# A change to a kernel

A Trainium2 kernel in Tile. Each change is traced through the code before it is run; then its result is given, and at the end why.

## The kernel

This version passes the check below. Parts that the changes do not touch are left out, as marked.

~~~python
from contextlib import ExitStack
import concourse.bass as bass
import concourse.tile as tile
from concourse import mybir
from concourse.masks import make_identity
from concourse._compat import with_exitstack
F32 = mybir.dt.float32
FR = mybir.dt.float32r
F16 = mybir.dt.float16
BF16 = mybir.dt.bfloat16
I32 = mybir.dt.int32
AF = mybir.ActivationFunctionType
OP = mybir.AluOpType
AX = mybir.AxisListType
P = 128
# ... lines 16 to 22 stand in the diff
    tc: tile.TileContext,
    x: bass.AP,
    src: bass.AP,
    dst: bass.AP,
    edge_weight: bass.AP,
    wencT: bass.AP,
    benc: bass.AP,
    wdecT: bass.AP,
    bdec: bass.AP,
    conv: bass.AP,
    linT: bass.AP,
    w1T: bass.AP,
    b1: bass.AP,
    out: bass.AP,
):
    nc = tc.nc
    N, D = x.shape
    E = src.shape[0]
    EMB = conv.shape[0]
    T = 125
    NT = N // T
    KD = D // P
    EC = EMB // T
    CH = 2 * T
    NCH = N // CH
    HALF = D // 2
    GS = 5
    NG = N // GS
    NB = NG // T
    GRAN = 8
    WIN = P
    NW = (E - WIN) // GRAN + 1
    NS = E // GRAN
    PB = 5
    APARTS = ((0, 4), (4, 4), (8, 2))
# ... lines 58 to 71 stand in the diff
            i = self.free.pop(0)
            t = mem.tile(shape, dtype, tag=f"{self.tag}{i}", name=name)
            self.of[name] = i
            return t
# ... lines 76 to 138 stand in the diff
            nc.vector.bn_stats(st[:, i, :], xt[:, i * HALF : (i + 1) * HALF])
        nc.vector.bn_aggr(mv, st)
    def scale_of(mv, rs):
        ve = small.tile([T, 1], F32, name="ve")
        nc.vector.tensor_scalar_add(ve, mv[:, 1:2], EPS)
        nc.gpsimd.tensor_tensor(rs[:, 0:1], ve, half_neg[:T, 0:1], op=OP.pow)
        nc.vector.scalar_tensor_tensor(
            rs[:, 1:2], mv[:, 0:1], -1.0, rs[:, 0:1], op0=OP.mult, op1=OP.mult
        )
    def transposed(hn, hT, lT, at):
        for q in range(2):
            p = ps_t.tile([P, 4, T], F32, tag="pt", name="pt")
            for k in range(4):
                kk = 4 * q + k
                nc.tensor.transpose(p[:, k, :], hn[:, kk * P : (kk + 1) * P], ident[:T, :T])
# ... lines 154 to 161 stand in the diff
                    start=(part == 0 and n == 0), stop=(part == 2 and n == len(terms) - 1),
                )
    edges = {}
    def edge_starts():
        smp = const.tile([T, NS // T], F32, name="smp")
        nc.vector.tensor_copy(smp, dsb[:, :, 0])
        ps = [ps_t.tile([P, 4, T], F32, tag="pt", name=f"pstart{b}") for b in range(NB)]
        nj = NS // T // 2
        for h in range(2):
            cmp = big.tile([T, nj, NG], BF16, f"cmp{h}")
            for j in range(nj):
                jj = h * nj + j
                nc.vector.tensor_scalar(
                    cmp[:, j, :], thr[:T], smp[:, jj : jj + 1], None, op0=OP.is_gt
                )
            for b in range(NB):
                for j in range(nj):
                    nc.tensor.matmul(
                        ps[b][:T, 0, 0:1], cmp[:, j, b * T : (b + 1) * T], ones_b[:T],
                        start=(h == 0 and j == 0), stop=(h == 1 and j == nj - 1),
                    )
            big.give(f"cmp{h}")
        sf = const.tile([T, NB], F32, name="sf")
        row = const.tile([T, NB], I32, name="row")
        for b in range(NB):
            nc.vector.tensor_scalar(
                sf[:, b : b + 1], ps[b][:T, 0, 0:1], -1.0, 0.0, op0=OP.add, op1=OP.max
            )
        nc.vector.tensor_scalar(row, sf, float(NW - 1), None, op0=OP.min)
        edges["row"] = row
    def edge_gather():
        row = edges["row"]
        ed = big.tile([T, NB, 3, WIN], F32, "ed")
        for b in range(NB):
            nc.gpsimd.indirect_dma_start(
                out=ed[:, b].rearrange("p f e -> p (f e)"), out_offset=None,
                in_=win.rearrange("r f e -> r (f e)"),
                in_offset=bass.IndirectOffsetOnAxis(ap=row[:, b : b + 1], axis=0),
            )
        wk = big.tile([T, 7, NB, WIN], F32, "wk")
        sf, df, dd, m, a, key, r = (wk[:, i] for i in range(7))
        f5 = mid.tile([T, NB, 5, WIN], BF16, "f5")
        nc.vector.tensor_copy(sf, ed[:, :, 0, :].bitcast(I32))
        nc.vector.tensor_copy(df, ed[:, :, 1, :].bitcast(I32))
        nc.vector.tensor_tensor(
            dd, df, base_f.unsqueeze(2).to_broadcast([T, NB, WIN]), op=OP.subtract
        )
        nc.vector.tensor_scalar(m, dd, 0.0, None, op0=OP.is_ge)
        hit = const.tile([T, 1], F32, name="hit")
        nc.vector.scalar_tensor_tensor(
# ... lines 212 to 218 stand in the diff
        nc.vector.scalar_tensor_tensor(f5[:, :, 0, :], a, -float(T), sf, op0=OP.mult, op1=OP.add)
        nc.vector.scalar_tensor_tensor(key, a, float(GS), dd, op0=OP.mult, op1=OP.add)
        nc.vector.scalar_tensor_tensor(key, key, 1.0, m, op0=OP.add, op1=OP.mult)
        nc.vector.tensor_scalar(f5[:, :, 1, :], key, -1.0, None, op0=OP.add)
        w = ed[:, :, 2, :]
        nc.vector.tensor_copy(f5[:, :, 2, :], w)
        nc.vector.tensor_sub(r, w, f5[:, :, 2, :])
# ... lines 226 to 233 stand in the diff
                nc.tensor.transpose(p[:, f, :T], f5[:, b, f, :], ident_b[:T, :T])
            gs = slice(b * T, (b + 1) * T)
            nc.vector.tensor_copy(eb[:, gs], p[:, 0, :T].unsqueeze(2).to_broadcast([P, T, 2]))
            nc.vector.tensor_copy(ek[:, gs], p[:, 1, :T].unsqueeze(2).to_broadcast([P, T, 2]))
            for q in range(3):
# ... lines 239 to 265 stand in the diff
        )
        nc.vector.tensor_tensor(
            pairs(mv[:, :, 1:4, :]),
# ... lines 269 to 274 stand in the diff
            nc.tensor.matmul(
                p[:, g, :], left, mv[:, g, 0:2, :].rearrange("p q m -> p (q m)"),
                start=True, stop=False,
# ... lines 278 to 295 stand in the diff
        )
# ... lines 297 to 343 stand in the diff
        n = rows - (extra is not None)
        shape = view.shape[1:]
        size = 1
        for s in shape:
            size *= s
# ... lines 349 to 355 stand in the diff
        nc.gpsimd.tensor_sub(w[:, 1, :size], f[:, :size], w[:, 0, :size])
        mid.give(f"{name}f")
        return w
    def load_square(ap, name):
        v = ap.rearrange("(k p) e -> p k e", p=T)
        ws = [load_split(T, v[:, 2 * j : 2 * j + 2, :], f"{name}{j}") for j in range(2)]
# ... lines 362 to 368 stand in the diff
            p = ps_acc.tile([P, 512], F32, tag="acc", name="plin")
            product(
                p[:T, :CH],
                [
                    ([lin(k, s)[:, es] for s in range(2)], [hT[c][:, s, k, :] for s in range(2)])
                    for k in range(EC)
# ... lines 375 to 381 stand in the diff
            ns = slice(i * T, (i + 1) * T)
            product(
                p[:T, :EMB],
                [
                    ([hT[c][:, s, k, ns] for s in range(2)], [cv(k, s) for s in range(2)])
                    for k in range(EC)
                ],
# ... lines 389 to 396 stand in the diff
            terms = []
            for (a0, n), t in zip(APARTS, A[c]):
                for a in range(n):
                    s_ = a0 + a
                    terms.append(
                        (
                            [h2[s_ // 2][:, s, s_ % 2, es] for s in range(2)],
                            [t[:, s, a, :] for s in range(2)],
                        )
# ... lines 406 to 474 stand in the diff
            p = ps_acc.tile([P, 512], F32, tag="acc", name="pdec")
            terms = []
            for k in range(EC):
                r = T + (k == 0)
                terms.append(
                    (
                        [aggT[c][:r, s, k, ns] for s in range(2)],
                        [wdec[k][:r, s, cs] for s in range(2)],
                    )
                )
            product(p[:T, :], terms)
# ... lines 486 to 563 stand in the diff
@with_exitstack
def tile_any_edges(
    ctx: ExitStack,
    tc: tile.TileContext,
    x: bass.AP,
    src: bass.AP,
    dst: bass.AP,
    edge_weight: bass.AP,
    wencT: bass.AP,
    benc: bass.AP,
    wdecT: bass.AP,
    bdec: bass.AP,
    conv: bass.AP,
    linT: bass.AP,
    w1T: bass.AP,
    b1: bass.AP,
    out: bass.AP,
):
    nc = tc.nc
    N, D = x.shape
    E = src.shape[0]
    EMB = conv.shape[0]
    NN = N * N
    NT = -(-N // P)
    KD = D // P
    EC = 4
    EP = EMB // EC
    HALF = D // 2
    NC = -(-E // P)
    node_tiles = [(t * P, min(P, N - t * P)) for t in range(NT)]
    node_chunks = [(t, node_tiles[t : t + 4]) for t in range(0, NT, 4)]
    const = ctx.enter_context(tc.tile_pool(name="const", bufs=1))
    small = ctx.enter_context(tc.tile_pool(name="small", bufs=3))
    dram = ctx.enter_context(tc.tile_pool(name="dram", bufs=1, space=bass.MemoryType.DRAM))
    ps_acc = ctx.enter_context(tc.tile_pool(name="ps_acc", bufs=4, space=bass.MemoryType.PSUM))
    ps_t = ctx.enter_context(tc.tile_pool(name="ps_t", bufs=2, space=bass.MemoryType.PSUM))
    ps_mm = ctx.enter_context(tc.tile_pool(name="ps_mm", bufs=2, space=bass.MemoryType.PSUM))
    tables = [dram.tile([NN + P, 2], F32, name=f"table{r}") for r in range(TABLES)]
    key_d = dram.tile([NC, P], F32, name="key_d")
    ident = const.tile([P, P], F32, name="ident")
    make_identity(nc, ident)
    eps = const.tile([P, 1], F32, name="eps")
    nc.vector.memset(eps, EPS)
    x1 = [const.tile([P, D], F32, name=f"x1_{t}") for t in range(NT)]
    hh = const.tile([P, EC * N + NT * EMB], F32, tag="hh", name="hh")
    hlT = hh[:EP, : EC * N].rearrange("p (c n) -> p c n", c=EC)
    h2 = hh[:, EC * N :].rearrange("p (t e) -> p t e", t=NT)
    wts = const.tile([P, KD * EMB + 2 * EC * EMB], F32, tag="wts", name="wts")
    wenc_sb = wts[:, : KD * EMB].rearrange("p (k e) -> p k e", k=KD)
    conv_sb = wts[:EP, KD * EMB : KD * EMB + EC * EMB].rearrange("p (k e) -> p k e", k=EC)
    lin_sb = wts[:EP, KD * EMB + EC * EMB :].rearrange("p (k e) -> p k e", k=EC)
    wdec_sb = const.tile([EP, EC, D], F32, name="wdec_sb")
    benc_sb = const.tile([EP, EC], F32, name="benc_sb")
    bias_d = const.tile([P, D], F32, tag="bias", name="bias_d")
    def layernorm_stats(t, pt, mv):
        st = small.tile([P, 2, 6], F32, name="st")
        for i in range(2):
            nc.vector.bn_stats(st[:pt, i, :], x1[t][:pt, i * HALF : (i + 1) * HALF])
        nc.vector.bn_aggr(mv, st[:pt])
    def layernorm_scale(n, m, mv, rs):
        nc.scalar.activation(rs[:n, :m, 0], mv[:n, :m, 1], AF.Sqrt, bias=eps[:n], scale=1.0)
        nc.vector.reciprocal(rs[:n, :m, 0], rs[:n, :m, 0])
        nc.vector.scalar_tensor_tensor(
            rs[:n, :m, 1], mv[:n, :m, 0], -1.0, rs[:n, :m, 0], op0=OP.mult, op1=OP.mult
        )
    with tc.tile_pool(name="first", bufs=2) as work, tc.tile_pool(name="edges", bufs=1) as ep:
        zeros = ep.tile([P, N], F32, name="zeros")
        nc.gpsimd.memset(zeros, 0.0)
        ndiff = ep.tile([P, P], I32, name="ndiff")
        nc.gpsimd.iota(ndiff, pattern=[[1, P]], base=0, channel_multiplier=-1)
        spare_i = ep.tile([P, 1], I32, name="spare_i")
        nc.gpsimd.iota(spare_i, pattern=[[0, 1]], base=NN, channel_multiplier=1)
        for r in range(TABLES):
            rows = tables[r][:NN, :].rearrange("(s d) c -> s (d c)", s=N)
            for t, (n0, pt) in enumerate(node_tiles):
                for i in range(2):
                    nc.scalar.dma_start(rows[n0 : n0 + pt, i * N : (i + 1) * N], zeros[:pt, :])
            nc.scalar.dma_start(tables[r][NN:, :], zeros[:, :2])
        full, tail = E // P, E % P
        keycol = ep.tile([P, NC], F32, name="keycol")
        for c0 in range(0, NC, P):
# ... lines 645 to 647 left out
            for what, arr in (("s", src), ("d", dst)):
                e = work.tile([P, P], I32, tag=f"edge_{what}", name=f"edge_{what}{c0}")
# ... lines 650 to 657 left out
                ids.append(e)
            key = work.tile([P, P], F32, name=f"key{c0}", tag="key")
            nc.vector.scalar_tensor_tensor(
                key[:n], ids[0][:n], float(N), ids[1][:n], op0=OP.mult, op1=OP.add
            )
            nc.sync.dma_start(key_d[c0 : c0 + n, :], key[:n])
            pk = ps_t.tile([P, 4, P], F32, tag="pt", name=f"pk{c0}")
            nc.tensor.transpose(pk[:, 0, :n], key[:n, :], ident[:n, :n])
            nc.vector.tensor_copy(keycol[:, c0 : c0 + n], pk[:, 0, :n])
        count_w = ep.tile([P, P], F32, name="count_w")
        nc.vector.tensor_scalar(count_w, ndiff, 0.0, EARLIER, op0=OP.is_lt, op1=OP.mult)
# ... lines 669 to 684 left out
        def scatter(b):
# ... lines 686 to 699 left out
            for w in sorted({w for _, w in chunks}, reverse=True):
                c = [c for c, v in chunks if v == w]
                j, cs = slice(c[0] - c0, c[-1] + 1 - c0), slice(c[0], c[-1] + 1)
# ... lines 703 to 718 left out
        for t, (n0, pt) in enumerate(node_tiles):
# ... lines 720 to 727 left out
        def edges(n):
# ... lines 729 to 734 left out
        mv = ep.tile([P, NT, 2], F32, name="mv1")
        nc.vector.memset(mv, 0.0)
        rs = ep.tile([P, NT, 2], F32, name="rs1")
        for t, (n0, pt) in enumerate(node_tiles):
# ... lines 739 to 742 left out
        hT = ep.tile([EP, EC, N], F32, name="hT")
        for c0, tiles in [(t, node_tiles[t : t + 2]) for t in range(0, NT, 2)]:
# ... lines 745 to 747 left out
            for i, (n0, pt) in enumerate(tiles):
                t = c0 + i
                hn = work.tile([P, D], F32, tag="hn", name=f"hn{t}")
# ... lines 751 to 754 left out
                for g in range(2):
                    p = ps_t.tile([P, 4, P], F32, tag="pt", name=f"pt{t}_{g}")
                    for k in range(4):
                        kk = 4 * g + k
# ... lines 759 to 764 left out
            for ec in range(EC):
                p = ps_acc.tile([P, 512], F32, tag="acc", name=f"ph{c0}_{ec}")
# ... lines 767 to 771 left out
                nc.scalar.activation(
                    hT[:, ec, m0 : m0 + nodes], p[:EP, :nodes], AF.Sigmoid,
                    bias=benc_sb[:, ec : ec + 1], scale=1.0,
                )
            for i, (n0, pt) in enumerate(tiles):
                p = ps_mm.tile([P, 512], F32, tag="mm", name=f"ph2_{c0 + i}")
# ... lines 778 to 784 left out
                p = ps_acc.tile([P, 512], F32, tag="acc", name=f"pl{c0}_{ec}")
# ... lines 786 to 795 left out
    bias_1 = const.tile([P, D], F32, tag="bias", name="bias_1")
    nc.sync.dma_start(bias_1, b1.partition_broadcast(P))
    second = ctx.enter_context(tc.tile_pool(name="second", bufs=1))
# ... lines 799 to 803 left out
    rs2 = second.tile([P, NT, 2], F32, name="rs2")
    for n, (t0, tiles) in enumerate(node_chunks):
        m0 = tiles[0][0]
        nodes = sum(pt for _, pt in tiles)
        acc = [ps_acc.tile([P, 512], F32, tag="acc", name=f"pa{n}_{ec}") for ec in range(EC)]
        for s, (s0, sp) in enumerate(node_tiles):
            parts = []
            for r in range(TABLES):
                raw = second.tile([P, 512, 2], F32, tag="raw", bufs=4, name=f"raw{n}_{s}_{r}")
                view = tables[r][:NN, :].rearrange("(s d) c -> s d c", s=N)
# ... lines 814 to 824 left out
            p = ps_t.tile([P, 4, P], F32, tag="pt", name=f"pc{n}_{s}")
# ... lines 826 to 834 left out
        aggT = second.tile([EP, EC, 512], F32, tag="aggT", name=f"aggT{n}")
        for ec in range(EC):
# ... lines 837 to 839 left out
        for i, (n0, pt) in enumerate(tiles):
            t = t0 + i
            for half in range(2):
                p = ps_mm.tile([P, 512], F32, tag="mm", name=f"pd{t}_{half}")
                cols = slice(half * HALF, (half + 1) * HALF)
# ... lines 845 to 854 left out
    dinv = second.tile([P, NT], F32, name="dinv")
    nc.vector.tensor_reduce(dinv, degp, AX.X, OP.add)
    nc.scalar.activation(dinv, dinv, AF.Sqrt, bias=1.0, scale=1.0)
    nc.vector.reciprocal(dinv, dinv)
    for t, (n0, pt) in enumerate(node_tiles):
        nc.vector.tensor_add(cT[:pt, t, n0 : n0 + pt], cT[:pt, t, n0 : n0 + pt], ident[:pt, :pt])
    g = const.tile([P, NT, D], F32, tag="hh", name="g")
    for t, (n0, pt) in enumerate(node_tiles):
        hn = second.tile([P, D], F32, tag="raw", bufs=4, name=f"hn2_{t}")
# ... lines 864 to 867 left out
        for q in range(2):
            p = ps_t.tile([P, 4, P], F32, tag="pt", name=f"pt2_{t}_{q}")
            for k in range(4):
                kk = 4 * q + k
# ... lines 872 to 875 left out
        for half in range(2):
            cols = slice(half * HALF, (half + 1) * HALF)
            p = ps_mm.tile([P, 512], F32, tag="mm", name=f"pg{t}_{half}")
# ... lines 879 to 885 left out
    for t, (n0, pt) in enumerate(node_tiles):
        o = second.tile([P, D], F32, tag="raw", bufs=4, name=f"o{t}")
        for half in range(2):
            cols = slice(half * HALF, (half + 1) * HALF)
            p = ps_acc.tile([P, 512], F32, tag="acc", name=f"po{t}_{half}")
# ... lines 891 to 900 left out
def kernel(x, src, dst, edge_weight, L0_gnn_wenc, L0_gnn_benc, L0_gnn_wdec, L0_gnn_bdec,
# ... lines 902 to 914 left out
    for name, a in ins.items():
        a = _np.ascontiguousarray(a)
        arrays[f"in_{name}_dram"] = a
        args.append(nc.dram_tensor(f"in_{name}_dram", a.shape, mybir.dt.from_np(a.dtype), kind="ExternalInput").ap())
    args.append(nc.dram_tensor("out_0_dram", tuple(x.shape), F32, kind="ExternalOutput").ap())
# ... lines 920 to 925 left out
~~~

## The check

Each version is built for the chip and then run in the instruction-level simulator with its race detector on. The run must end, and the outputs must be finite and agree with the reference within bounds. A version can fail by a data race, a semaphore race, a deadlock, NaN or inf, wrong values, a read of memory that it has not written, or a refusal by the build. The simulator fills memory that was never written with NaN and refuses most reads of bytes that still belong to an earlier tile. Tile gives a tile its slot at its first write; tiles of one tag take their slots in the order in which the code first writes them, while other ready work may be reordered; a deadlock over slots is found when the kernel is built.

## Change 1, to the kernel above

~~~diff
--- before.py
+++ after.py
@@ -16,7 +16,7 @@
 EPS = 1e-5
 MAGIC = 1.5 * 2.0**23
 N_BIG = 18
-N_MID = 9
+N_MID = 14
 @with_exitstack
 def kernel_body(
     ctx: ExitStack,
@@ -58,14 +58,13 @@
     const = ctx.enter_context(tc.tile_pool(name="const", bufs=1))
     mem = ctx.enter_context(tc.tile_pool(name="mem", bufs=1))
     small = ctx.enter_context(tc.tile_pool(name="small", bufs=4))
-    oh = ctx.enter_context(tc.tile_pool(name="oh", bufs=2))
     dram = ctx.enter_context(tc.tile_pool(name="dram", bufs=1, space=bass.MemoryType.DRAM))
     ps_acc = ctx.enter_context(tc.tile_pool(name="ps_acc", bufs=4, space=bass.MemoryType.PSUM))
     ps_t = ctx.enter_context(tc.tile_pool(name="ps_t", bufs=2, space=bass.MemoryType.PSUM))
     ps_oh = ctx.enter_context(tc.tile_pool(name="ps_oh", bufs=2, space=bass.MemoryType.PSUM))
     class Slots:
-        def __init__(self, tag, n, free_bytes):
-            self.tag, self.free_bytes = tag, free_bytes
+        def __init__(self, tag, n):
+            self.tag = tag
             self.free = list(range(n))
             self.of = {}
         def tile(self, shape, dtype, name):
@@ -76,63 +75,38 @@
         def give(self, *names):
             for name in names:
                 self.free.append(self.of.pop(name))
-    big = Slots("big", N_BIG, 8192)
-    mid = Slots("mid", N_MID, 4096)
+    big = Slots("big", N_BIG)
+    mid = Slots("mid", N_MID)
     win = dram.tile([NW, 3, WIN], F32, name="win")
     x1_d = dram.tile([N, D], F32, name="x1_d")
     c_d = dram.tile([NT, T, N], BF16, name="c_d")
+    dinv_d = dram.tile([N], F32, name="dinv_d")
+    def move(dst_, src_):
+        n = dst_.shape[0]
+        m = n - n % 16
+        nc.sync.dma_start(dst_[:m], src_[:m])
+        if m < n:
+            nc.sync.dma_start(dst_[m:], src_[m:])
     wenc = []
     wenc_v = wencT.rearrange("(k p) e -> p k e", p=P)
     xs = {}
     def load_x(t):
         xs[t] = mid.tile([T, D], F32, f"x{t}")
-        nc.sync.dma_start(xs[t], x[t * T : (t + 1) * T, :])
+        move(xs[t], x[t * T : (t + 1) * T, :])
     def load_wenc(j):
         f = mid.tile([P, 2, EMB], F32, f"wencf{j}")
         nc.scalar.dma_start(f, wenc_v[:, 2 * j : 2 * j + 2, :])
         w = big.tile([P, 2, 2, EMB], FR, f"wenc{j}")
         nc.scalar.copy(w[:, 0], f)
-        nc.vector.tensor_sub(w[:, 1], f, w[:, 0])
+        (nc.vector if j % 2 == 0 else nc.gpsimd).tensor_sub(w[:, 1], f, w[:, 0])
         mid.give(f"wencf{j}")
         wenc.append(w)
-    dsb = const.tile([T, NS // T, GRAN], I32, name="dsb")
     load_x(0)
     load_x(1)
     ident = const.tile([P, P], F32, name="ident")
     make_identity(nc, ident)
-    ident_b = const.tile([P, P], BF16, name="ident_b")
-    nc.vector.tensor_copy(ident_b, ident)
-    for j in range(KD // 2):
-        load_wenc(j)
-    nc.sync.dma_start(dsb, dst.rearrange("(p j g) -> p j g", p=T, g=GRAN))
-    for i, a in enumerate((src, dst, edge_weight)):
-        v = bass.AP(a.tensor, a.offset, [[GRAN, NW], [1, WIN]])
-        if a.dtype != F32:
-            v = v.bitcast(F32)
-        nc.sync.dma_start(win[:, i, :], v)
-    benc_sb = const.tile([T, EC], F32, name="benc_sb")
-    nc.scalar.dma_start(benc_sb, benc)
     half_neg = const.tile([P, NT], F32, name="half_neg")
     nc.vector.memset(half_neg, -0.5)
-    ones_b = const.tile([P, 1], BF16, name="ones_b")
-    nc.vector.memset(ones_b, 1.0)
-    ones_f = const.tile([P, 1], F32, name="ones_f")
-    nc.vector.memset(ones_f, 1.0)
-    iota_i = const.tile([P, NG], I32, name="iota_i")
-    nc.gpsimd.iota(iota_i, pattern=[[GS, NG]], base=0, channel_multiplier=0)
-    thr = const.tile([P, NG], F16, name="thr")
-    nc.vector.tensor_copy(thr, iota_i)
-    iota_c = const.tile([P, P], I32, name="iota_c")
-    nc.gpsimd.iota(iota_c, pattern=[[1, P]], base=0, channel_multiplier=0)
-    cols = const.tile([P, P], BF16, name="cols")
-    nc.vector.tensor_copy(cols, iota_c)
-    base_i = const.tile([T, NB], I32, name="base_i")
-    nc.gpsimd.iota(base_i, pattern=[[GS * T, NB]], base=0, channel_multiplier=GS)
-    base_f = const.tile([T, NB], F32, name="base_f")
-    nc.vector.tensor_copy(base_f, base_i)
-    def pairs(ap):
-        names = "abcdef"[: len(ap.shape) - 1]
-        return ap.rearrange(f"{' '.join(names)} (y z) -> {' '.join(names)} y z", z=2)
     def stats(xt, mv):
         st = small.tile([T, 2, 6], F32, name="st")
         for i in range(2):
@@ -154,8 +128,59 @@
             ks = slice(4 * q, 4 * q + 4)
             nc.scalar.copy(hT[:, ks, at], p)
             nc.vector.tensor_sub(lT[:, ks, at], p, hT[:, ks, at])
+    hn = {}
+    def normed(c):
+        hi = big.tile([P, KD, CH], FR, f"hnh{c}")
+        lo = big.tile([P, KD, CH], FR, f"hnl{c}")
+        for i in range(2):
+            t = 2 * c + i
+            mv = small.tile([T, 2], F32, name="mv")
+            rs = small.tile([T, 2], F32, name="rs")
+            stats(xs[t], mv)
+            scale_of(mv, rs)
+            nc.scalar.activation(xs[t], xs[t], AF.Relu, bias=rs[:, 1:2], scale=rs[:, 0:1])
+            transposed(xs[t], hi, lo, slice(i * T, (i + 1) * T))
+            mid.give(f"x{t}")
+        hn[c] = (hi, lo)
+    for j in range(KD // 2):
+        load_wenc(j)
+    normed(0)
+    benc_sb = const.tile([T, EC], F32, name="benc_sb")
+    nc.sync.dma_start(benc_sb, benc)
+    dsb = const.tile([T, NS // T, GRAN], I32, name="dsb")
+    move(dsb, dst.rearrange("(p j g) -> p j g", p=T, g=GRAN))
+    load_x(2)
+    load_x(3)
+    for i, a in enumerate((src, dst, edge_weight)):
+        v = bass.AP(a.tensor, a.offset, [[GRAN, NW], [1, WIN]])
+        if a.dtype != F32:
+            v = v.bitcast(F32)
+        move(win[:, i, :], v)
+    ident_b = const.tile([P, P], BF16, name="ident_b")
+    nc.vector.tensor_copy(ident_b, ident)
+    ones_b = const.tile([P, 1], BF16, name="ones_b")
+    nc.vector.memset(ones_b, 1.0)
+    ones_f = const.tile([P, 1], F32, name="ones_f")
+    nc.vector.memset(ones_f, 1.0)
+    ints = mid.tile([P, 512], I32, "ints")
+    nc.gpsimd.iota(ints[:, :NG], pattern=[[GS, NG]], base=0, channel_multiplier=0)
+    thr = const.tile([P, NG], F16, name="thr")
+    nc.vector.tensor_copy(thr, ints[:, :NG])
+    nc.gpsimd.iota(ints[:, NG : NG + P], pattern=[[1, P]], base=0, channel_multiplier=0)
+    cols = const.tile([P, P], BF16, name="cols")
+    nc.vector.tensor_copy(cols, ints[:, NG : NG + P])
+    nc.gpsimd.iota(
+        ints[:T, NG + P : NG + P + NB], pattern=[[GS * T, NB]], base=0, channel_multiplier=GS
+    )
+    base_f = const.tile([T, NB], F32, name="base_f")
+    nc.vector.tensor_copy(base_f, ints[:T, NG + P : NG + P + NB])
+    mid.give("ints")
+    def pairs(ap):
+        names = "abcdef"[: len(ap.shape) - 1]
+        return ap.rearrange(f"{' '.join(names)} (y z) -> {' '.join(names)} y z", z=2)
+    PARTS = ((0, 0), (0, 1), (1, 0))
     def product(p, terms):
-        for part, (i, j) in enumerate(((0, 0), (0, 1), (1, 0))):
+        for part, (i, j) in enumerate(PARTS):
             for n, (left, right) in enumerate(terms):
                 nc.tensor.matmul(
                     p, left[i], right[j],
@@ -212,7 +237,6 @@
             m.rearrange("p b e -> p (b e)"), dd.rearrange("p b e -> p (b e)"), float(GS),
             m.rearrange("p b e -> p (b e)"), op0=OP.is_lt, op1=OP.mult, accum_out=hit,
         )
-        edges["hit"] = hit
         nc.vector.tensor_scalar(a, sf, 1.0 / T, -0.496, op0=OP.mult, op1=OP.add)
         nc.vector.tensor_scalar(a, a, MAGIC, None, op0=OP.add)
         nc.vector.tensor_scalar(a, a, -MAGIC, None, op0=OP.add)
@@ -226,8 +250,9 @@
         nc.vector.tensor_copy(f5[:, :, 3, :], r)
         nc.vector.tensor_sub(f5[:, :, 4, :], r, f5[:, :, 3, :])
         eb = const.tile([P, NG, 2], BF16, name="eb")
-        ek = const.tile([P, NG, 2], BF16, name="ek")
-        ew = const.tile([P, NG, 3, 2], BF16, name="ew")
+        ed4 = mid.tile([P, NG * 8], BF16, "ed4")
+        ek = ed4[:, : NG * 2].rearrange("p (g z) -> p g z", z=2)
+        ew = ed4[:, NG * 2 :].rearrange("p (g q z) -> p g q z", q=3, z=2)
         for b in range(NB):
             p = ps_t.tile([P, 5, T + 1], BF16, tag="pt", name=f"pe{b}")
             for f in range(5):
@@ -239,27 +264,29 @@
                 nc.vector.tensor_copy(
                     ew[:, gs, q], p[:, 2 + q, :T].unsqueeze(2).to_broadcast([P, T, 2])
                 )
-        edges.update(eb=eb, ek=ek, ew=ew)
+        hp = ps_t.tile([P, 4, T], F32, tag="pt", name="hp")
+        nc.tensor.matmul(hp[:1, 0, 0:1], hit, ones_f[:T], start=True, stop=True)
+        hit_i = const.tile([1, 1], I32, name="hit_i")
+        nc.vector.tensor_copy(hit_i, hp[:1, 0, 0:1])
+        edges.update(eb=eb, ek=ek, ew=ew, hit=hit_i)
         big.give("ed", "wk")
         mid.give("f5")
     A = {}
     C = {}
     degp = const.tile([T, NT, NT], F32, name="degp")
-    def begin_a(c):
-        A[c] = [big.tile([T, 2, n, CH], FR, f"A{c}_{i}") for i, (_, n) in enumerate(APARTS)]
-    def end_a(c):
-        big.give(*(f"A{c}_{i}" for i in range(len(APARTS))))
-    def adjacency(c, i):
-        g0 = (c * CH) // GS + i * PB
-        gs = slice(g0, g0 + PB)
-        M = GS * NT
+    M = GS * NT
+    STEPS = CH // (PB * GS)
+    built = []
+    def one_hots(n):
+        gs = slice(n * PB, (n + 1) * PB)
         eb, ek, ew = edges["eb"], edges["ek"], edges["ew"]
-        bo = oh.tile([P, PB, P], BF16, name="bo")
+        t = mid.tile([P, PB * (P + 4 * M)], BF16, f"oh{n}")
+        bo = t[:, : PB * P].rearrange("p (g b) -> p g b", g=PB)
+        mv = t[:, PB * P :].rearrange("p (g q m) -> p g q m", g=PB, q=4)
         nc.vector.tensor_tensor(
             pairs(bo), pairs(cols).unsqueeze(1).to_broadcast([P, PB, P // 2, 2]),
             eb[:, gs].unsqueeze(2).to_broadcast([P, PB, P // 2, 2]), op=OP.is_equal,
         )
-        mv = oh.tile([P, PB, 4, M], BF16, name="mv")
         nc.vector.tensor_tensor(
             pairs(mv[:, :, 0, :]), pairs(cols[:, :M]).unsqueeze(1).to_broadcast([P, PB, M // 2, 2]),
             ek[:, gs].unsqueeze(2).to_broadcast([P, PB, M // 2, 2]), op=OP.is_equal,
@@ -269,6 +296,12 @@
             pairs(mv[:, :, 0, :]).unsqueeze(2).to_broadcast([P, PB, 3, M // 2, 2]),
             ew[:, gs].unsqueeze(3).to_broadcast([P, PB, 3, M // 2, 2]), op=OP.mult,
         )
+        built.append((n, bo, mv))
+    def adjacency():
+        n, bo, mv = built.pop(0)
+        c, i = divmod(n, STEPS)
+        if i == 0:
+            A[c] = [big.tile([T, 2, m, CH], FR, f"A{c}_{q}") for q, (_, m) in enumerate(APARTS)]
         p = ps_oh.tile([P, PB, 2 * M], F32, name="poh")
         for g in range(PB):
             left = bo[:, g, :]
@@ -278,18 +311,17 @@
             )
             nc.tensor.matmul(p[:, g, M:], left, mv[:, g, 2, :], start=False, stop=False)
             nc.tensor.matmul(p[:, g, M:], left, mv[:, g, 3, :], start=False, stop=True)
+        mid.give(f"oh{n}")
         v = p[:T].rearrange("p g (w a d) -> p w a g d", w=2, d=GS)
         at = slice(i * PB * GS, (i + 1) * PB * GS)
-        for (a0, n), t in zip(APARTS, A[c]):
-            hi, lo = (
-                t[:, s, :, at].rearrange("p a (g d) -> p a g d", d=GS) for s in range(2)
-            )
-            nc.scalar.copy(hi, v[:, 1, a0 : a0 + n])
-            nc.vector.tensor_sub(lo, v[:, 1, a0 : a0 + n], hi)
+        for (a0, m), t in zip(APARTS, A[c]):
+            hi, lo = (t[:, s, :, at].rearrange("p a (g d) -> p a g d", d=GS) for s in range(2))
+            nc.scalar.copy(hi, v[:, 1, a0 : a0 + m])
+            nc.vector.tensor_sub(lo, v[:, 1, a0 : a0 + m], hi)
         per = T // (PB * GS)
-        j, k = divmod(c * (CH // (PB * GS)) + i, per)
+        j, k = divmod(n, per)
         if k == 0:
-            C[j] = oh.tile([T, NT, T], BF16, name="cnt")
+            C[j] = mid.tile([T, NT, T], BF16, f"cnt{j}")
         nc.scalar.copy(
             C[j][:, :, k * PB * GS : (k + 1) * PB * GS].rearrange("p a (g d) -> p a g d", d=GS),
             v[:, 0],
@@ -297,47 +329,55 @@
         if k == per - 1:
             nc.vector.tensor_add(C[j][:, j, :], C[j][:, j, :], ident_b[:T, :T])
             nc.vector.tensor_reduce(degp[:, :, j], C[j], AX.X, OP.add)
-            nc.sync.dma_start(c_d[:, :, j * T : (j + 1) * T].rearrange("a p d -> p a d"), C[j])
-    todo_a = [(c, i) for c in range(NCH) for i in range(CH // (PB * GS))]
-    def more_a(n):
-        for _ in range(n):
-            c, i = todo_a.pop(0)
-            if i == 0:
-                begin_a(c)
-            adjacency(c, i)
+            move(c_d[:, :, j * T : (j + 1) * T].rearrange("a p d -> p a d"), C[j])
+            mid.give(f"cnt{j}")
+    todo = list(range(NG // PB))
+    owed = [0.0]
+    def edge_work(n):
+        owed[0] += n
+        while owed[0] >= 1 - 1e-6 and (todo or built):
+            owed[0] -= 1
+            if todo:
+                one_hots(todo.pop(0))
+            if len(built) > 1 or not todo:
+                adjacency()
     hT = {}
-    def encode(c):
-        hi = big.tile([P, KD, CH], FR, f"hnh{c}")
-        lo = big.tile([P, KD, CH], FR, f"hnl{c}")
-        for i in range(2):
-            t = 2 * c + i
-            mv = small.tile([T, 2], F32, name="mv")
-            rs = small.tile([T, 2], F32, name="rs")
-            stats(xs[t], mv)
-            scale_of(mv, rs)
-            nc.scalar.activation(xs[t], xs[t], AF.Relu, bias=rs[:, 1:2], scale=rs[:, 0:1])
-            transposed(xs[t], hi, lo, slice(i * T, (i + 1) * T))
-            mid.give(f"x{t}")
-        h = big.tile([T, 2, EC, CH], FR, f"hT{c}")
-        hf = mid.tile([T, EC, CH], F32, f"hf{c}")
-        for ec in range(EC):
-            p = ps_acc.tile([P, 512], F32, tag="acc", name="penc")
-            es = slice(ec * T, (ec + 1) * T)
-            product(
-                p[:T, :CH],
-                [
-                    ([wenc[k // 2][:, s, k % 2, es] for s in range(2)], (hi[:, k, :], lo[:, k, :]))
-                    for k in range(KD)
-                ],
-            )
-            nc.scalar.activation(
-                hf[:, ec, :], p[:T, :CH], AF.Sigmoid, bias=benc_sb[:, ec : ec + 1], scale=1.0
-            )
-        nc.scalar.copy(h[:, 0], hf)
-        nc.vector.tensor_sub(h[:, 1], hf, h[:, 0])
-        hT[c] = h
+    def encoded(c, ec, p):
+        hf = mid.tile([T, CH], F32, f"hf{c}_{ec}")
+        nc.scalar.activation(
+            hf, p[:T, :CH], AF.Sigmoid, bias=benc_sb[:, ec : ec + 1], scale=1.0
+        )
+        nc.scalar.copy(hT[c][:, 0, ec, :], hf)
+        nc.vector.tensor_sub(hT[c][:, 1, ec, :], hf, hT[c][:, 0, ec, :])
+        mid.give(f"hf{c}_{ec}")
+    def encode(c, between):
+        hi, lo = hn[c]
+        hT[c] = big.tile([T, 2, EC, CH], FR, f"hT{c}")
+        def left(k, ec, s):
+            return wenc[k // 2][:, s, k % 2, ec * T : (ec + 1) * T]
+        if c == 0:
+            ps = [ps_acc.tile([P, 512], F32, tag="acc", name="penc") for _ in range(EC)]
+            for k in range(KD):
+                for ec in range(EC):
+                    for n, (i, j) in enumerate(PARTS):
+                        nc.tensor.matmul(
+                            ps[ec][:T, :CH], left(k, ec, i), (hi, lo)[j][:, k, :],
+                            start=(k == 0 and n == 0), stop=(k == KD - 1 and n == 2),
+                        )
+                if k == 3:
+                    between(0)
+            for ec in range(EC):
+                encoded(c, ec, ps[ec])
+        else:
+            for ec in range(EC):
+                p = ps_acc.tile([P, 512], F32, tag="acc", name="penc")
+                product(
+                    p[:T, :CH],
+                    [([left(k, ec, s) for s in range(2)], (hi[:, k, :], lo[:, k, :])) for k in range(KD)],
+                )
+                encoded(c, ec, p)
+                between(ec)
         big.give(f"hnh{c}", f"hnl{c}")
-        mid.give(f"hf{c}")
     def load_split(rows, view, name, extra=None):
         f = mid.tile([rows, 1024], F32, f"{name}f")
         w = big.tile([rows, 2, 1024], FR, name)
@@ -349,7 +389,7 @@
         fv = f[:n, :size]
         if len(shape) == 2:
             fv = fv.rearrange("p (a b) -> p a b", a=shape[0])
-        nc.sync.dma_start(fv, view)
+        move(fv, view)
         if extra is not None:
             nc.sync.dma_start(f[n:rows, :size], extra.rearrange("(a b) -> a b", a=1))
         nc.scalar.copy(w[:, 0, :size], f[:, :size])
@@ -362,7 +402,7 @@
         return lambda k, s: ws[k // 2][:, s, (k % 2) * EMB : (k % 2 + 1) * EMB]
     hl = {}
     h2 = {}
-    def linear(c, lin):
+    def linear(c, lin, between):
         hl[c] = mid.tile([T, EC, CH], F32, f"hl{c}")
         for ec in range(EC):
             es = slice(ec * T, (ec + 1) * T)
@@ -375,7 +415,8 @@
                 ],
             )
             nc.scalar.copy(hl[c][:, ec, :], p[:T, :CH])
-    def convolve(c, cv):
+            between()
+    def convolve(c, cv, between):
         h2[c] = big.tile([T, 2, 2, EMB], FR, f"h2_{c}")
         for i in range(2):
             p = ps_acc.tile([P, 512], F32, tag="acc", name="pconv")
@@ -389,8 +430,10 @@
             )
             nc.scalar.copy(h2[c][:, 0, i, :], p[:T, :EMB])
             nc.vector.tensor_sub(h2[c][:, 1, i, :], p[:T, :EMB], h2[c][:, 0, i, :])
+            between()
         big.give(f"hT{c}")
-    def aggregate(c):
+    aggT = {}
+    def aggregate(c, between):
         for ec in range(EC):
             es = slice(ec * T, (ec + 1) * T)
             p = ps_acc.tile([P, 512], F32, tag="acc", name="pagg")
@@ -406,69 +449,76 @@
                     )
             product(p[:T, :CH], terms)
             nc.vector.tensor_add(hl[c][:, ec, :], hl[c][:, ec, :], p[:T, :CH])
-        end_a(c)
-    edge_starts()
-    for c in range(NCH):
-        if c == 1:
-            edge_gather()
-        if c + 1 < NCH:
-            load_x(2 * c + 2)
-            load_x(2 * c + 3)
-        if c == 3:
-            lin = load_square(linT, "lin")
-        encode(c)
-        if c >= 3:
-            more_a(5)
-    big.give(*(f"wenc{j}" for j in range(KD // 2)))
-    cv = load_square(conv, "conv")
-    for c in range(NCH):
-        linear(c, lin)
-        more_a(2)
-    big.give("lin0", "lin1")
-    for c in range(NCH):
-        convolve(c, cv)
-        more_a(2)
-    big.give("conv0", "conv1")
-    wdec_v = wdecT.rearrange("(k p) e -> p k e", p=T)
-    wdec = [
-        load_split(T + (k == 0), wdec_v[:, k, :], f"wdec{k}", bdec if k == 0 else None)
-        for k in range(EC)
-    ]
-    w1_v = w1T.rearrange("(k p) e -> p k e", p=P)
-    w1 = []
-    aggT = {}
+            between()
+        big.give(*(f"A{c}_{i}" for i in range(len(APARTS))))
     def split_agg(c):
         a = big.tile([T + 1, 2, EC, CH], FR, f"agg{c}")
         nc.gpsimd.memset(a[96:, 0, 0, :].bitcast(F32), 1.0)
         nc.gpsimd.memset(a[96:, 1, 0, :].bitcast(F32), 0.0)
-        nc.scalar.copy(a[:T, 0], hl[c])
-        nc.vector.tensor_sub(a[:T, 1], hl[c], a[:T, 0])
+        for ec in range(EC):
+            nc.scalar.copy(a[:T, 0, ec], hl[c][:, ec])
+            nc.vector.tensor_sub(a[:T, 1, ec], hl[c][:, ec], a[:T, 0, ec])
         mid.give(f"hl{c}")
         aggT[c] = a
     for c in range(NCH):
-        aggregate(c)
-        if todo_a:
-            more_a(10)
-        if c >= 2:
-            for _ in range(2):
-                k = len(w1)
-                w1.append(load_split(P, w1_v[:, k, :], f"w1_{k}"))
-    big.give(*(f"h2_{c}" for c in range(NCH)))
-    while len(w1) < KD:
+        def between(ec):
+            if ec == 0 and c + 1 < NCH:
+                normed(c + 1)
+                if c + 2 < NCH:
+                    load_x(2 * c + 4)
+                    load_x(2 * c + 5)
+            if c == 0 and ec == 0:
+                edge_starts()
+            if c == 1 and ec == 1:
+                edge_gather()
+            if c >= 3:
+                edge_work(10 / 8)
+        encode(c, between)
+        if c == 3:
+            lin = load_square(linT, "lin")
+    big.give(*(f"wenc{j}" for j in range(KD // 2)))
+    cv = load_square(conv, "conv")
+    for c in range(NCH):
+        linear(c, lin, lambda: edge_work(0.5))
+    big.give("lin0", "lin1")
+    for c in range(NCH):
+        convolve(c, cv, lambda: edge_work(1))
+    big.give("conv0", "conv1")
+    wdec_v = wdecT.rearrange("(k p) e -> p k e", p=T)
+    wdec = []
+    def load_wdec():
+        k = len(wdec)
+        wdec.append(load_split(T + (k == 0), wdec_v[:, k, :], f"wdec{k}", bdec if k == 0 else None))
+    w1_v = w1T.rearrange("(k p) e -> p k e", p=P)
+    w1 = []
+    def load_w1():
         k = len(w1)
         w1.append(load_split(P, w1_v[:, k, :], f"w1_{k}"))
+    for c in range(NCH):
+        aggregate(c, lambda: edge_work(20 / 16))
+        if c >= 3:
+            load_wdec()
+            load_wdec()
+    big.give(*(f"h2_{c}" for c in range(NCH)))
     dinv = const.tile([T, NT], F32, name="dinv")
     deg = const.tile([T, NT], F32, name="deg")
     nc.vector.tensor_reduce(deg, degp, AX.X, OP.add)
     nc.gpsimd.tensor_tensor(dinv, deg, half_neg[:T], op=OP.pow)
+    nc.sync.dma_start(dinv_d.rearrange("(t p) -> p t", p=T), dinv)
     split_agg(0)
     rs2 = const.tile([T, NT, 2], F32, name="rs2")
+    y = []
+    load_x(0)
+    load_x(1)
     for t in range(NT):
         c, i = divmod(t, 2)
         if i == 0 and c + 1 < NCH:
             split_agg(c + 1)
+        if t + 2 < NT:
+            load_x(t + 2)
+        if 4 <= t < 6:
+            load_w1()
         ns = slice(i * T, (i + 1) * T)
-        load_x(t)
         xt = xs[t]
         for half in range(2):
             cs = slice(half * HALF, (half + 1) * HALF)
@@ -486,78 +536,123 @@
             nc.vector.tensor_add(xt[:, cs], xt[:, cs], p[:T, :])
         mv = small.tile([T, 2], F32, name="mv")
         stats(xt, mv)
+        move(x1_d[t * T : (t + 1) * T, :], xt)
         scale_of(mv, rs2[:, t, :])
         nc.vector.tensor_scalar(
             rs2[:, t, :], rs2[:, t, :], dinv[:, t : t + 1], None, op0=OP.mult
         )
-        nc.sync.dma_start(x1_d[t * T : (t + 1) * T, :], xt)
+        yf = mid.tile([T, D], F32, f"yf{t}")
+        nc.scalar.activation(yf, xt, AF.Relu, bias=rs2[:, t, 1:2], scale=rs2[:, t, 0:1])
         mid.give(f"x{t}")
+        yt = big.tile([T, 2, D], FR, f"y{t}")
+        nc.scalar.copy(yt[:, 0], yf)
+        nc.vector.tensor_sub(yt[:, 1], yf, yt[:, 0])
+        mid.give(f"yf{t}")
+        y.append(yt)
         if i == 1:
             big.give(f"agg{c}")
     big.give(*(f"wdec{k}" for k in range(EC)))
+    mid.give("ed4")
+    CPARTS = ((0, 4), (4, 4), (8, 2))
+    ct = {}
+    sc = const.tile([T, NT], F32, name="sc")
     b1_sb = mid.tile([T, D], F32, "b1")
     nc.sync.dma_start(b1_sb, b1.partition_broadcast(T))
-    g = []
-    for t in range(NT):
-        xt = mid.tile([T, D], F32, f"y{t}")
-        nc.sync.dma_start(xt, x1_d[t * T : (t + 1) * T, :])
-        nc.scalar.activation(xt, xt, AF.Relu, bias=rs2[:, t, 1:2], scale=rs2[:, t, 0:1])
-        hi = mid.tile([P, KD, T], FR, f"yh{t}")
-        lo = mid.tile([P, KD, T], FR, f"yl{t}")
-        transposed(xt, hi, lo, slice(0, T))
-        mid.give(f"y{t}")
-        tb = mid.tile([T, D], F32, f"tb{t}")
-        nc.gpsimd.tensor_scalar(tb, b1_sb, dinv[:, t : t + 1], None, op0=OP.mult)
-        gt = big.tile([T, 2, D], FR, f"g{t}")
-        for half in range(2):
+    dinv_b = [mid.tile([T, N // 2], F32, f"dinv_b{q}") for q in range(2)]
+    for q in range(2):
+        nc.sync.dma_start(
+            dinv_b[q], dinv_d[q * (N // 2) : (q + 1) * (N // 2)].partition_broadcast(T)
+        )
+    def counts(c):
+        ct[c] = [mid.tile([T, m, CH], FR, f"ct{c}_{q}") for q, (_, m) in enumerate(CPARTS)]
+        for i in range(2):
+            t = 2 * c + i
+            cr = mid.tile([T, N], BF16, f"cr{t}")
+            move(cr, c_d[t])
+            for k0, m in ((0, 4), (4, 4), (8, 2)):
+                p = ps_t.tile([P, 4, 2 * T], BF16, tag="pt", name="pct")
+                for k in range(m):
+                    kk = k0 + k
+                    nc.tensor.transpose(
+                        p[:T, k, :T], cr[:, kk * T : (kk + 1) * T], ident_b[:T, :T]
+                    )
+                nc.scalar.copy(ct[c][k0 // 4][:, :, i * T : (i + 1) * T], p[:T, :m, :T])
+            sp = small.tile([T, 2], F32, name="sp")
+            for q in range(2):
+                junk = mid.tile([T, N // 2], F32, f"junk{t}_{q}")
+                nc.vector.scalar_tensor_tensor(
+                    junk, cr[:, q * (N // 2) : (q + 1) * (N // 2)], 1.0, dinv_b[q],
+                    op0=OP.mult, op1=OP.mult, accum_out=sp[:, q : q + 1],
+                )
+                mid.give(f"junk{t}_{q}")
+            mid.give(f"cr{t}")
+            nc.vector.tensor_add(sc[:, t : t + 1], sp[:, 0:1], sp[:, 1:2])
+            nc.vector.tensor_scalar(
+                sc[:, t : t + 1], sc[:, t : t + 1], dinv[:, t : t + 1], None, op0=OP.mult
+            )
+    z = {}
+    def gathered(c):
+        z[c] = [mid.tile([P, 2, 2, CH], FR, f"z{c}_{q}") for q in range(KD // 2)]
+        groups = [list(range(4)), [4], [5], [6], [7]] if c == 0 else [[m] for m in range(KD)]
+        for ms in groups:
+            ps = [ps_acc.tile([P, 512], F32, tag="acc", name="pz") for _ in ms]
+            for k in range(NT):
+                for m, p in zip(ms, ps):
+                    for s in range(2):
+                        nc.tensor.matmul(
+                            p[:, :CH], y[k][:, s, m * P : (m + 1) * P], ct[c][k // 4][:, k % 4, :],
+                            start=(k == 0 and s == 0), stop=(k == NT - 1 and s == 1),
+                        )
+            for m, p in zip(ms, ps):
+                nc.scalar.copy(z[c][m // 2][:, 0, m % 2, :], p[:, :CH])
+                nc.vector.tensor_sub(
+                    z[c][m // 2][:, 1, m % 2, :], p[:, :CH], z[c][m // 2][:, 0, m % 2, :]
+                )
+        mid.give(*(f"ct{c}_{q}" for q in range(len(CPARTS))))
+    def finish(c):
+        tiles = [(2 * c + i, half) for i in range(2) for half in range(2)]
+        x1 = {}
+        for i in range(2):
+            t = 2 * c + i
+            x1[t] = mid.tile([T, D], F32, f"res{t}")
+            move(x1[t], x1_d[t * T : (t + 1) * T, :])
+            nc.vector.scalar_tensor_tensor(
+                x1[t], b1_sb, sc[:, t : t + 1], x1[t], op0=OP.mult, op1=OP.add
+            )
+        ps = {th: ps_acc.tile([P, 512], F32, tag="acc", name="pout") for th in tiles}
+        def mm(th, m, n):
+            t, half = th
+            i, j = PARTS[n]
+            nc.tensor.matmul(
+                ps[th][:T, :], z[c][m // 2][:, i, m % 2, (t % 2) * T : (t % 2 + 1) * T],
+                w1[m][:, j, half * HALF : (half + 1) * HALF],
+                start=(m == 0 and n == 0), stop=(m == KD - 1 and n == 2),
+            )
+        for m in range(KD // 2):
+            for th in tiles:
+                for n in range(3):
+                    mm(th, m, n)
+        for th in tiles:
+            t, half = th
+            for m in range(KD // 2, KD):
+                for n in range(3):
+                    mm(th, m, n)
             cs = slice(half * HALF, (half + 1) * HALF)
-            p = ps_acc.tile([P, 512], F32, tag="acc", name="pw1")
-            product(
-                p[:T, :],
-                [
-                    ((hi[:, k, :], lo[:, k, :]), [w1[k][:, s, cs] for s in range(2)])
-                    for k in range(KD)
-                ],
-            )
-            nc.vector.tensor_add(tb[:, cs], tb[:, cs], p[:T, :])
-            nc.scalar.copy(gt[:, 0, cs], tb[:, cs])
-            nc.vector.tensor_sub(gt[:, 1, cs], tb[:, cs], gt[:, 0, cs])
-        mid.give(f"yh{t}", f"yl{t}", f"tb{t}")
-        g.append(gt)
-    big.give(*(f"w1_{k}" for k in range(KD)))
-    for t in range(NT):
-        cr = mid.tile([T, N], BF16, f"cr{t}")
-        nc.sync.dma_start(cr, c_d[t])
-        ct = big.tile([T, NT, T], FR, f"ct{t}")
-        for q in range(2):
-            p = ps_t.tile([P, 5, T + 1], BF16, tag="pt", name="pct")
-            for k in range(5):
-                kk = 5 * q + k
-                nc.tensor.transpose(p[:T, k, :T], cr[:, kk * T : (kk + 1) * T], ident_b[:T, :T])
-            nc.scalar.copy(ct[:, 5 * q : 5 * q + 5, :], p[:T, :, :T])
-        mid.give(f"cr{t}")
-        xt = mid.tile([T, D], F32, f"z{t}")
-        nc.sync.dma_start(xt, x1_d[t * T : (t + 1) * T, :])
-        for half in range(2):
-            cs = slice(half * HALF, (half + 1) * HALF)
-            p = ps_acc.tile([P, 512], F32, tag="acc", name="pout")
-            for k in range(NT):
-                for s in range(2):
-                    nc.tensor.matmul(
-                        p[:T, :], ct[:, k, :], g[k][:, s, cs],
-                        start=(k == 0 and s == 0), stop=(k == NT - 1 and s == 1),
-                    )
             nc.vector.scalar_tensor_tensor(
-                xt[:, cs], p[:T, :], dinv[:, t : t + 1], xt[:, cs], op0=OP.mult, op1=OP.add
-            )
-            nc.sync.dma_start(out[t * T : (t + 1) * T, cs], xt[:, cs])
-        mid.give(f"z{t}")
-        big.give(f"ct{t}")
-    hp = ps_t.tile([P, 4, T], F32, tag="pt", name="hp")
-    nc.tensor.matmul(hp[:1, 0, 0:1], edges["hit"], ones_f[:T], start=True, stop=True)
-    hit_i = const.tile([1, 1], I32, name="hit_i")
-    nc.vector.tensor_copy(hit_i, hp[:1, 0, 0:1])
-    return nc.values_load(hit_i, min_val=0, max_val=E)
+                x1[t][:, cs], ps[th][:T, :], dinv[:, t : t + 1], x1[t][:, cs],
+                op0=OP.mult, op1=OP.add,
+            )
+            move(out[t * T : (t + 1) * T, cs], x1[t][:, cs])
+        mid.give(*(f"res{2 * c + i}" for i in range(2)), *(f"z{c}_{q}" for q in range(KD // 2)))
+    counts(0)
+    while len(w1) < KD:
+        load_w1()
+    for c in range(NCH):
+        gathered(c)
+        if c + 1 < NCH:
+            counts(c + 1)
+        finish(c)
+    return nc.values_load(edges["hit"], min_val=0, max_val=E)
 TABLES = 2
 BLK = 8
 EARLIER = 1024.0
~~~

### Trace

1. Hunks in order.
- `N_MID` goes from 9 to 14, and pool `oh` is removed.
- `Slots` loses `free_bytes`.
- `dinv_d` and `move` are added, and the start-up code is reordered. `normed(c)` now makes `hnh`/`hnl`, and the iotas share `ints`.
- In `edge_gather`, `ek`/`ew` move into mid tile `ed4`, and the `hit` sum moves there.
- `adjacency` is split into `one_hots` and `adjacency`, joined by the list `built`. `oh{n}` and `cnt{j}` become mid slots.
- `edge_work` with the balance `owed` replaces `more_a`.
- `encode`, `linear`, `convolve` and `aggregate` take a `between` callback.
- The decode loop makes `y`. The tail becomes `counts`, `gathered` and `finish`.

2. Sizes. `APARTS` covers 10 tiles of `T = 125`, so N = 1250, NT = 10, CH = 250, NCH = 5, NG = 250, NB = 2 and M = 50. `load_square` uses k up to 3, and the rate `10 / 8` over two chunks agrees, so EC = 4 and EMB = 500. `w1_v` and two 512-wide halves give D = 1024 and KD = 8. `STEPS = CH // (PB * GS)` = 250/25 = 10, and `todo` has 250/5 = 50 entries.

3. Does SBUF still hold? Big is 18 × 8192 = 147456 bytes and mid is 14 × 4096 = 57344 bytes, together 204800. The Trainium skill puts the usable space at about 208 KiB, so about 8,000 remain. The visible const tiles, padded to 32 bytes, are ident 512, ident_b 256, thr 512, cols 256, eb 1024, degp 416 and roughly 700 of small ones: about 3676. `small` is about 192 × 4 = 768. That is 4444 plus `dsb` and `smp`, which take 4.5 bytes per partition for each 125 edges. E is not printed, so the total cannot be closed; for E = 20000 it is near 5200, under the 8,000 or so that remain.

4. Do tiles fit their slots? `oh{n}` is 5 × (128 + 200) × 2 = 3280, `ed4` is 4000, `ct` 4000, `z` 4000, `cnt` 2500, `junk` 2500, and `yf`, `res` and `b1` 4096 each. In big, `y` is 8192, `A` at most 8000 and `wk` 7168. All are within their slots.

5. Can `self.free.pop(0)` meet an empty list? Big:
- Encode of chunk 3 has wenc 4, hT 4, hn 4 and A0's 3, so 15. After `lin` and hT4 it is 16.
- Convolve peaks with lin gone, at conv 2, A 9, and hT plus h2 at 6: 17.
- Decode at t = 9 has wdec 4, w1 2, agg 1 and y 10: 17.
- The tail has y 10 and w1 8: 18, exactly the limit.

Mid peaks near 12: in `counts(1)`, z0 4, ct1 3, dinv_b 2, b1 1, cr 1 and junk 1. Neither list runs dry.

6. PSUM: 4 + 2 + 2 = 8 banks. `encode(0)` holds all four `acc` tiles, and its `between(0)` uses only `pt` tiles. `edge_starts` holds both `pt` buffers and asks for no third. `gathered(0)` opens four `pz`, reads them out, then goes one at a time. `finish` opens four. Each group has its own bank, so the `first_mm` clearing over a whole bank that the Trainium skill's PSUM page describes cannot cross groups. No slot cycle appears.

7. New names before use. `normed(0)` runs after `half_neg`, `ident` and both `load_x`. `normed(c + 1)` runs in chunk c before its `encode`. `edges["row"]` is set in chunk 0 and read in chunk 1. `eb`/`ek`/`ew` are set in chunk 1 and first read in chunk 3. `dinv_d` is written before the `dinv_b` reads, as a tracked DRAM tile.

8. Does `edge_work` finish each A chunk before `aggregate(c)` reads it? One paid step runs:
`if todo:` / `one_hots(todo.pop(0))` / `if len(built) > 1 or not todo:` / `adjacency()`.
Step 1 builds n = 0, leaving `built` at length 1 with `todo` non-empty, so there is no adjacency. Step 2 builds n = 1 and consumes n = 0. Step k consumes n = k − 2. Step 50 pops the last of `todo`, making `built` [48, 49]; one `adjacency()` takes 48. It is an `if`, so 49 remains. Only step 51 consumes 49.

9. Steps paid:
- Encode chunks 3 and 4: 8 calls × 1.25 = 10.
- Linear: 20 × 0.5 = 10, running total 20.
- Convolve: 10 × 1 = 10, total 30.
- Each `aggregate`: 4 × 1.25 = 5, paid after each `ec`.

All fractions are exact in binary, so the balance is 0 at each of these marks.

10. Requirements:
- `aggregate(0)` starts after 30 steps, with n through 28 done; it needs 9.
- `aggregate(1)` starts after 35, n through 33; needs 19.
- `aggregate(2)` starts after 40, n through 38; needs 29.
- `aggregate(3)` starts after 45, n through 43; needs 39.
- `aggregate(4)` starts after 50, n through 48; it needs 49.

The last one is short by one.

11. What is missing? For n = 49, `divmod(49, 10)` = (4, 9), so `at = slice(225, 250)` of all three A4 parts, hi and lo. The only writers are `nc.scalar.copy(hi, ...)` and `nc.vector.tensor_sub(lo, ...)` in that call. Yet `aggregate(4, ...)` at ec = 0 builds terms `[t[:, s, a, :] for s in range(2)]`, all 250 columns, and runs `product(p[:T, :CH], terms)` before its first `between()`. Step 51 falls in that `between()`, after the matmuls in program order. Dependencies follow code order, so the late write waits for the read rather than supplying it.

12. Does a line close it? No drain of `built` stands between `aggregate(3)` and `aggregate(4)`: only two `load_wdec()` calls, which do not touch A. The A4 tiles are allocated at n = 40 in `aggregate(2)`, on recycled big slots. Columns 225 to 249 of each row therefore hold an earlier tile's bytes (or NaN if the place was never covered). ec = 1 to 3 see complete data, since step 51 has run by then.

13. Remaining places. `ed4` is given after the whole edge loop, and step 51 precedes that. The `ct` transposes write bf16 from 4-byte-aligned starts 500 bytes apart; an odd count zeroes only a padding half-word. `split_agg` memsets rows 96 and up before the copies of rows below 125, in order. None adds a fault.

14. Weighing. The one-step lag of the pipeline meets a budget of exactly 50 before the last aggregation, so the first matmuls of `aggregate(4)` should read A4 columns nobody has written. This follows from program order on every schedule. The forecast is a refused read of unwritten or stale tile bytes, ahead of any NaN or wrong sums it would otherwise cause.

Verdict before the run: it reads memory that it has not written, or goes out of bounds (chance of passing: 4 in 100).

### Result

The version read memory that it had not written, or went out of bounds.

~~~text
RuntimeError: Attempt to read data for sbuf tensor A4_0_3058 (id: 203) accessed memory that's potentially conflicting with
  - conv1_1409 (line 72, id: 145)
~~~

## Trying a fix

Steps 8 to 12 found this. The refused read is of `A4_0`, whose unwritten bytes still belong to `conv1`, the earlier holder of that big slot. The repair must run `adjacency()` for n = 49 within step 50; `edge_work` holds the faulty `if`.

~~~diff
--- before.py
+++ after.py
@@ -340,5 +340,5 @@
             if todo:
                 one_hots(todo.pop(0))
-            if len(built) > 1 or not todo:
+            while len(built) > 1 or (built and not todo):
                 adjacency()
     hT = {}
~~~

Until `todo` is empty the `while` runs exactly as often as the `if`. At step 50 it consumes 48 and then 49, so all columns of the A4 tiles are written before `aggregate(4)`. The loop ends on an empty `built`. Slot peaks do not grow: `oh49` is given earlier, and two `poh` tiles fit two buffers. The risk left is a fault in the rewritten tail, which the stopped run may not have reached. Chance of passing: 89 in 100.

The patched version passed the check.

The run confirms that the patched version passes the check; it was not run on a chip. The patch cures the fault, since the last columns are now written before they are read. It gives up only the placing of the last `adjacency()` between matmuls of `aggregate(4)`. "The repair must run `adjacency()` for n = 49 within step 50" is too strong: draining `built` just before `aggregate(4)` would also do.

## Why change 1 failed

The deciding rule comes from the check and the message: most reads of bytes still belonging to an earlier tile are refused, as the read of `A4_0` here was, and a write placed later in the code does not supply an earlier read.

On a chip (not run) the code settles that ec = 0 would sum stale `conv1` values, so the result would be harmed too. The starting kernel was protected because `more_a` built without a lag, and `more_a(10)` after aggregates 0 and 1 finished all 50 entries ahead.

The trace in hindsight. The forecast was right. Steps 8 to 11 decided it and hold. Step 12's stale-bytes reading is confirmed by the message; its alternative of never-covered NaN did not occur for the named tile. One sentence of step 6 is too wide: "Each group has its own bank" does not hold for `poh`, whose five groups share one bank (5 × 100 × 4 = 2000 bytes). The code finishes each of them before it starts the next, as in the starting kernel, so no fault follows.

The slot counts of step 5 recount to 15, 16, 17, 17 and 18 in big and 12 in mid. Step 3 left the space total open because E is not printed; the patched version has the same pools and passes, so that doubt is settled. The pass also agrees with what steps 6 and 13 conclude, as far as the check goes. The trace named no second fault, and the run showed none.

To carry over. When a produce-and-consume loop is given a one-stage lag, count the calls paid before each reader and check that every entry the reader needs has been consumed by then. Once the producer list is empty, the entries still pending must be drained before their reader, whether in the same step or in a later one.
